# A change to a kernel

A Trainium2 kernel in raw Bass. Each change is traced through the code before it is run; then its result is given, and at the end why.

## The inputs

From the reference program:

~~~python
kernel_name = 'mk_seq_preln_d1_jaxref_r4_6a69b6'
~~~

The reference program's inputs, by name, type and shape:

~~~text
L0_attn_x: float32 [2, 1024, 512]
L0_attn_w_qkv: float32 [512, 1536]
L0_attn_w_out: float32 [512, 512]
L0_attn_decay_param: float32 [16]
L0_ffn_gate_w: float32 [512, 8]
L0_ffn_w_gate: float32 [8, 512, 352]
L0_ffn_w_up: float32 [8, 512, 352]
L0_ffn_w_down: float32 [8, 352, 512]
L0_ffn_sw_gate: float32 [512, 704]
L0_ffn_sw_up: float32 [512, 704]
L0_ffn_sw_down: float32 [704, 512]
~~~

## The kernel

This version passes the check below. Parts that the changes do not touch are left out, as marked.

~~~python
from contextlib import ExitStack
import concourse.bass as bass
from concourse import mybir
P = 128
F32 = mybir.dt.float32
F32R = mybir.dt.float32r
F16 = mybir.dt.float16
BF16 = mybir.dt.bfloat16
I32 = mybir.dt.int32
U32 = mybir.dt.uint32
ALU = mybir.AluOpType
ACT = mybir.ActivationFunctionType
AX_X = mybir.AxisListType.X
LN_EPS = 1e-5
DEN_EPS = 1e-6
HID_SCALE = 2.0 ** -23
LN_SCALE = 2.0 ** 11
PICK_SCALE = 2.0 ** 15
def preln_decay_attention_moe(nc, x, w_qkv, w_out, decay, gate_w, w_gate, w_up, w_down,
                              sw_gate, sw_up, sw_down, out):
    B, S, D = x.shape
    T = B * S
    HEADS = decay.shape[0]
    DH = D // HEADS
    E, _, F = w_gate.shape
    KC = D // P
    NT = T // P
    BLK = 512
    TPB = BLK // P
    NB = T // BLK
    BPS = S // BLK
# ... lines 32 to 43 left out
    with ExitStack() as ctx:
        def sb(name, shape, dt=F32, stack=ctx):
            return stack.enter_context(nc.sbuf_tensor(name, shape, dt))
        def psum(name, shape, dt=F32, stack=ctx):
            return stack.enter_context(nc.psum_tensor(name, shape, dt))
# ... lines 49 to 63 left out
        SETS = E + 1
# ... lines 65 to 67 left out
        scale = sb("scale", [P, SETS, 3])
# ... lines 69 to 84 left out
        asb = lambda name, shape, dt=F32: sb(name, shape, dt, attn)
        wq_h = asb("wq_h", [P, KC, 3 * D], F32R)
        wq_l = asb("wq_l", [P, KC, 3 * D], F32R)
        wo_h = asb("wo_h", [P, KC, D], F32R)
        wo_l = asb("wo_l", [P, KC, D], F32R)
        head_of = asb("head_of", [P, DH])
        of_head = asb("of_head", [P, KC, P])
        dec = asb("dec", [P, KC])
        carry = asb("carry", [P, 2, KC])
        x_res = asb("x_res", [P, 2, D])
        stats = asb("stats", [P, 2, 6])
# ... lines 96 to 105 stand in the diff
        xnT_l = asb("xnT_l", [P, 2, KC, BLK], F32R)
        exp_z = asb("exp_z", [P, 2, BLK])
        relu_z = asb("relu_z", [P, 2, BLK])
        run_k = asb("run_k", [P, BLK])
        run_kv = asb("run_kv", [P, BLK])
        qk = asb("qk", [P, 2, BLK])
        whole = ExitStack()
        num = sb("num", [P, 2, KC, BLK], stack=whole)
# ... lines 114 to 119 stand in the diff
        xn2_hl = asb("xn2_hl", [P, 2, 2 * D], F16)
        xg_odd = asb("xg_odd", [P, 2 * KC, P], F16)
        last_raw = asb("last_raw", [P, DN])
        attn.close()
# ... lines 124 to 191 left out
        ring = [psum(f"ring{i}", [P, BLK], stack=pa) for i in range(RING)]
        ps_den = psum("ps_den", [P, BLK], stack=pa)
# ... lines 194 to 198 left out
        ps_y = psum("ps_y", [P, D], stack=pm)
        psum("ps_free", [P, 512], stack=pm)
        ps_u = psum("ps_u", [P, 512], stack=pm)
        ps_rt = psum("ps_rt", [P, 512], stack=pm)
# ... lines 203 to 211 stand in the diff
            gin1 g_mm u_mm silu_s hid_s turned_h hidTh_s hidT_s y_mm y_s yo0 yo1""".split()
        s = {n: sem(n) for n in names}
        block = ctx.enter_context(nc.Block())
        blocks = range(NB)
        chunks = range(KC)
# ... lines 217 to 232 left out
        pieces = [(E, m // HALVES, m % HALVES, raw, done) for m, (raw, done) in enumerate(zip(shared_raw, shared_done))]
# ... lines 234 to 257 left out
        def x_rows(t):
            return (x_res if t in (2, 3) else x_in)[:, t % 2, :]
        def x_loaded(t):
            return (s[f"xs{t % 2}"], 16) if t in (2, 3) else (s[f"xl{t % 2}"], 16 * (t // 2 + (t < 2)))
        def turned_x(t):
            return ps_den[:, :].rearrange("p (k q) -> p k q", k=KC) if t < TPB and t % 2 else turn[:, :, :]
        NORM_STEP = 1
        SPLIT_STEP = 9
        assert NT * 2 * E <= 512 and NORM_STEP + SHARED_PIECES < 2 * KC < SPLIT_STEP <= NB * KC - SHARED_PIECES
# ... lines 267 to 271 left out
        def bank(eng, freed_by, value):
# ... lines 273 to 275 left out
            release.append((s[freed_by], value))
# ... lines 277 to 282 left out
                    (w[OVER:P, (FC - 1) * D:DN], src[full:F, :])]
        def load_expert(eng, e):
            for dst, src in [(routed_raw[:, e, at:at + GU].rearrange("p (k f) -> p k f", f=F),
                              src[e].rearrange("(k p) f -> p k f", p=P))
# ... lines 287 to 292 stand in the diff
        @block.tensor
        def _(pe):
            def split_product(ps, pairs):
                steps = []
# ... lines 297 to 315 left out
            def turn_x1(t):
                pe.wait_ge(s["xn1"], t + 1)
                if t >= TPB:
                    turn_free()
                elif t >= 2:
                    pe.wait_ge(s["lo1"], t - 1)
                turned.append((s["lo1"], t + 1))
                for k in chunks:
                    ins = pe.transpose(turned_x(t)[:, k, :], xn[:, k * P:(k + 1) * P], ident[:, :])
                ins.then_inc(s["turned1"], 1)
            def gate_norms():
                pe.wait_ge(s["over_0"], 1)
                pe.wait_ge(s["gw_sq_s"], 1)
                pe.matmul(ps_gate[:, 0:KC * E], ones_h[:, :], gw_sq[:, :], start=True, stop=True).then_inc(s["gw_mm"], 1)
            def project(n, c, z):
                if n == 0 and c == 0:
                    pe.wait_ge(s["w_lo"], KC * {1: 1, 2: 2, 0: 3}[z])
                i = n * KC + c
                name, freed = {0: ("q", "q_act"), 1: ("k", "k_act"), 2: ("v", "kv_s")}[z]
                items[(n, c, name)] = len(release)
                ps = bank(pe, freed, i + 1)
                pairs = []
                for k in chunks:
                    cols = slice(z * D + c * P, z * D + (c + 1) * P)
                    pairs.append(((wq_h[:, k, cols], wq_l[:, k, cols]), (xnT_h[:, n % 2, k, :], xnT_l[:, n % 2, k, :])))
                split_product(ps[:, :], pairs).then_inc(s[name + "_mm"], 1)
            def sum_heads(n, c):
                i = n * KC + c
                if i == 1:
# ... lines 345 to 351 stand in the diff
            last_banks = [(turn[:, :, :].rearrange("p k q -> p (k q)"), None), (ring[1], 1), (ring[2], 2), (ring[4], 4)]
            def last_bank(c, freed_by, value):
                ps, m = last_banks[c]
                if freed_by == "a_s":
                    if m is None:
                        turn_free()
                    else:
                        pe.wait_ge(*release[ring_use(m)])
                else:
# ... lines 361 to 367 stand in the diff
                        ps = bank(pe, "a_s", n * KC + c + 1)
                    else:
                        ps = last_bank(c, "a_s", 0)
                    rows = slice(DH * c, DH * (c + 1))
                    pe.matmul(ps[:, :], of_head[rows, c, :], den[rows, :], start=True, stop=True,
                              tile_position=(DH * c, 0)).then_inc(s["ex_mm"], 1)
            def output(n, j):
                pe.wait_ge(s["al_s"], (n + 1) * KC)
                if n == 0 and j == 0:
                    pe.wait_ge(s["w_lo"], PARTS)
                if n < NB - 1:
                    items[(n, j, "out")] = len(release)
                    ps = bank(pe, "x2_s", n * TPB + j + 1)
                else:
                    ps = last_bank(j, "x2_s", 0)
                tok = slice(j * P, (j + 1) * P)
                split_product(ps[:, :], [((at_h[:, k, tok], at_l[:, n % 2, k, tok]), (wo_h[:, k, :], wo_l[:, k, :]))
                                         for k in chunks]).then_inc(s["out_mm"], 1)
            def gate(t):
# ... lines 387 to 392 left out
                for k in chunks:
                    pe.matmul(ps_gate[:, at:at + 2 * E], xg[:, k, :], gw_hl[:, k, :], start=(k == 0), stop=False)
                for k in chunks:
# ... lines 396 to 456 left out
            K, V, Q = 1, 2, 0
            for n in blocks:
                def before(step, *args):
                    if n:
                        step(n - 1, *args)
                def logits_of(j):
                    if n >= 2:
                        gate((n - 2) * TPB + j)
# ... lines 465 to 467 left out
                def next_x(j):
                    if n + 1 < NB:
                        turn_x1((n + 1) * TPB + j)
                pe.wait_ge(s["lo1"], (n + 1) * TPB)
                project(n, 0, K)
                before(sum_heads, KC - 1)
                project(n, 0, V)
                norm_step(n * KC)
                project(n, 0, Q)
                project(n, 1, K)
                if n == 0:
                    gate_norms()
# ... lines 480 to 487 stand in the diff
                project(n, 2, V)
                logits_of(2)
                sum_heads(n, 1)
                norm_step(n * KC + 2)
                next_x(1)
                project(n, 2, Q)
                next_x(2)
                logits_of(3)
                before(output, 0)
                project(n, 3, K)
                next_x(3)
                before(output, 1)
                project(n, 3, V)
                norm_step(n * KC + 3)
                before(output, 2)
                project(n, 3, Q)
                before(output, 3)
            ring_use = lambda b: max(m for m in range(len(release)) if m % RING == b)
            before_last = (NB - 2) * TPB
            last = (NB - 1) * TPB
            sum_heads(NB - 1, KC - 1)
            pe.wait_ge(s["split_s"], SHARED_PIECES)
            pe.wait_ge(*release[ring_use(0)])
            gate_w, up_w = shared_unit(0)
            gate_product(0, 0, 0, gate_w, True)
            pe.wait_ge(*release[ring_use(3)])
# ... lines 514 to 522 stand in the diff
            output(NB - 1, 1)
            gate(before_last + 3)
            output(NB - 1, 2)
            pe.wait_ge(s["x2_s"], last + 1)
            turn_hidden(0, True)
            output(NB - 1, 3)
            pe.wait_ge(s["x2_s"], last + 2)
            down_product(0, 0, shared_down(0), True, False, True)
            gate(last)
            for u in range(1, HALVES * NT):
# ... lines 533 to 543 left out
                if u == 1:
                    gate(last + 1)
                if u == 2:
                    gate(last + 2)
                    gate(last + 3)
# ... lines 549 to 573 left out
        def _(sp):
            def load_x(t):
                if t >= TPB:
                    sp.wait_ge(s["xn1"], t - 1)
                sp.dma_start(x_rows(t), xf[t * P:(t + 1) * P, :]).then_inc(x_loaded(t)[0], 16)
            def load_res(t):
                if t >= 2:
                    sp.wait_ge(s["x2_s"], t - 1)
                else:
                    sp.wait_ge(s["xn1"], TPB)
                sp.dma_start(x_res[:, t % 2, :], xf[t * P:(t + 1) * P, :]).then_inc(s[f"xr{t % 2}"], 16)
            def store_tile(t):
                sp.wait_ge(s["x2_s"], t + 1)
                if 2 <= t + 2 < NT:
                    load_res(t + 2)
                sp.dma_start(out[t * P:(t + 1) * P, :], x2[:, t % 2, :]).then_inc(s[f"x2_out{t % 2}"], 16)
            def turn_rows(t):
                sp.wait_ge(s["xn2_s"], t + 1)
                if t == 0:
                    sp.wait_ge(s["norm_mm"], SHARED_PIECES)
                if t >= 2:
                    sp.wait_ge(s["gate_mm"], t - 1)
# ... lines 596 to 601 stand in the diff
                    sp.wait_ge(s["u_mm"], HALVES * (t - 1))
                else:
                    sp.wait_ge(s["xn1"], NT)
                sp.dma_start_transpose(xT[:, t % 2], xn2_d[t * P:(t + 1) * P, :]).then_inc(s[f"xin{t % 2}"], 16)
            def turn_gathered(r, b):
                here, free = sp.to_reg(8 * (r - b) + 16), sp.to_reg(HALVES * NT + r - 1)
                sp.wait_ge(s["tables_s"], 1)
                sp.wait_ge(s[f"gin{b}"], here)
                sp.wait_ge(s["u_mm"], free)
                sp.dma_start_transpose(xT[:, b], x_job[:, b, :]).then_inc(s[f"xin{b}"], 16)
            def load_part(m):
                if m >= FREE_PARTS + 3:
                    sp.wait_ge(s["w_lo"], m - 2)
                rows = slice((m % KC) * P, (m % KC + 1) * P)
                src = w_qkv[rows, part_cols(m)] if m < QKV_PARTS else w_out[rows, :]
                sp.dma_start(raw(m), src).then_inc(raw_in(m)[0], 16)
# ... lines 618 to 621 left out
            sp.dma_start(gw[:, :, :], gate_w.rearrange("(k p) e -> p k e", p=P)).then_inc(s["gw_in"], 16)
# ... lines 623 to 632 left out
            sp.wait_ge(s["over_0"], 1)
            for dst, src in loads:
                sp.dma_start(dst, src).then_inc(s["shared_in"], 16)
            for m in range(QKV_PARTS + 1, PARTS):
                load_part(m)
            for n in range(NB + 2):
                for j in (0, 1):
                    if n and n + 1 < NB:
                        load_x((n + 1) * TPB + j)
                if n >= 2:
# ... lines 643 to 648 stand in the diff
                    turn_rows((n - 2) * TPB + 3)
                if n + 1 < NB:
                    load_x((n + 1) * TPB + 3)
                if n == NB - 1:
                    turn_tile(0)
                    turn_tile(1)
                for j in (0, 1):
                    if 1 <= n <= NB:
                        store_tile((n - 1) * TPB + j)
                        turn_rows((n - 1) * TPB + j)
                if n == NB:
# ... lines 660 to 662 left out
            for r in range(2):
                sp.wait_ge(s[f"gin{r}"], 16)
                sp.wait_ge(s["u_mm"], HALVES * (NT - 1 + r))
                sp.dma_start_transpose(xT[:, r], x_job[:, r, :]).then_inc(s[f"xin{r}"], 16)
            with sp.Fori(1, (JOBS - 1) // 2) as i:
# ... lines 668 to 670 left out
            for q in range(2):
                sp.wait_ge(s[f"yo{q}"], 16 * ((NT + JOBS - 1 - q) // 2 + 1))
        @block.gpsimd
        def _(pool):
            step = [0]
            def const(ins):
                step[0] += 1
                ins.then_inc(s["cst_a"], 1)
                pool.wait_ge(s["cst_a"], step[0])
            def band(ap, pattern, base, mult):
                const(pool.affine_select(out=ap, in_=ap, compare_op=ALU.is_ge, fill=0.0, base=base,
                                         pattern=pattern, channel_multiplier=mult))
            const(pool.memset(ident[:, :], 0.0))
            const(pool.affine_select(out=ident[:, :], in_=ident[:, :], compare_op=ALU.not_equal, fill=1.0,
# ... lines 685 to 702 stand in the diff
                pool.dma_start(dec[g * DH:(g + 1) * DH, :], bass.AP(decay.tensor, g, [[0, DH], [P // DH, KC]]),
                               allow_slow_non_contiguous=True).then_inc(s["dec_in"], 16)
            const(pool.memset(head_of[:, :], 1.0))
            band(head_of[:, :], [[-DH, DH]], 0, 1)
            band(head_of[:, :], [[DH, DH]], DH - 1, -1)
# ... lines 708 to 711 left out
            band(of_head[:, :, :], [[DH * DH, KC], [1, P]], 0, -DH)
            band(of_head[:, :, :], [[-DH * DH, KC], [-1, P]], DH - 1, DH)
            pool.nop().then_inc(s["consts"], 1)
            for n in range(NB + 2):
# ... lines 716 to 718 left out
                if n + 1 < NB:
                    for t in range(TPB):
                        rstd_1((n + 1) * TPB + t)
                for t in (0, 1):
                    if 1 <= n <= NB:
# ... lines 724 to 733 left out
            for ap, pat, b0, mult in ((iota_e, [[1, E]], 0, 0), (iota_j, [[1, JW]], 0, 0),
                                      (iota_p, [[1, P]], 0, 0), (token_1, [[0, TOPK], [P, NT]], 1, 1),
                                      (spare, [[0, 1]], T + 1, 1)):
                const(pool.iota(ap[:], pattern=pat, base=b0, channel_multiplier=mult,
# ... lines 738 to 790 left out
        def _(act):
            def hi_x(t):
                act.wait_ge(s["turned1"], t + 1)
                if t >= 2 * TPB:
                    act.wait_ge(s["q_mm"], KC * (t // TPB - 1))
                n, j = t // TPB, t % TPB
                act.copy(xnT_h[:, n % 2, :, j * P:(j + 1) * P], turned_x(t)).then_inc(s["hi1"], 1)
            def hi_w(m):
                act.wait_ge(*raw_in(m))
                act.copy(part_of(m, wq_h, wo_h), raw(m)).then_inc(s["w_hi"], 1)
            def phi_parts(n, c, which):
                i = n * KC + c
                item = k_item if which == 0 else q_item
                act.wait_ge(s["k_mm" if which == 0 else "q_mm"], i + 1)
                if i:
                    act.wait_ge(s["phik_s" if which == 0 else "num_s"], i)
                z = ring[item(n, c) % RING]
                act.activation(exp_z[:, which, :], z[:, :], ACT.Exp)
                act.activation(relu_z[:, which, :], z[:, :], ACT.Relu)\
                    .then_inc(s["k_act" if which == 0 else "q_act"], 1)
            def hi_a(n, c):
                i = n * KC + c
                act.wait_ge(s["a_s"], i + 1)
# ... lines 814 to 820 stand in the diff
                    act.wait_ge(s[f"xg{t % 2}"], 16 * (t // 2))
                act.copy(xn2_hl[:, t % 2, 0:D], xn2[:, :]).then_inc(s["hi2_s"], 1)
            def square(m):
                x, kind, h, w, done = pieces[m]
# ... lines 825 to 834 left out
            def upper(m):
                x, kind, h, w, done = pieces[m]
# ... lines 837 to 842 left out
                act.activation(done[:, 0:n], w, ACT.Copy, scale=scale[:, x, kind:kind + 1])\
                    .then_inc(s["upper_s"], 1)
            for t in range(TPB):
                hi_x(t)
# ... lines 847 to 849 left out
            act.wait_ge(s["dec_in"], 16 * (P // DH))
            act.activation(dec[:, :], dec[:, :], ACT.Exp, scale=-1.0).then_inc(s["dec_e"], 1)
            act.wait_ge(s["gw_in"], 16)
            def hi_gate():
                act.wait_ge(s["gw_set"], 5)
                act.activation(gw_hl[:, :, 0:E], gw[:, :, :], ACT.Copy, scale=gw_scale[:, 0:1]).then_inc(s["gw_h_s"], 1)
            def gate_silu(u, by, first=False):
                act.wait_ge(s["g_mm"], u + 1)
                if not first:
                    act.wait_ge(s["hid_s"], u)
                act.activation(silu[:, :], ps_g[:, 0:F], ACT.Silu, scale=by).then_inc(s["silu_s"], 1)
            def upper_hidT(u, first=False):
                act.wait_ge(s["turned_h"], u + 1)
                act.copy(hidT[:, 0], turn_h[:, 0:FC, :]).then_inc(s["hidTh_s"], 1)
            def move_y(t, b, first=False):
# ... lines 865 to 867 left out
                act.activation(y_job[:, b, :], ps_y[:, :], ACT.Copy, scale=y_scale[:, E:E + 1])\
# ... lines 869 to 873 left out
                    square(i - NORM_STEP)
                if 0 <= i - SPLIT_STEP < SHARED_PIECES:
                    upper(i - SPLIT_STEP)
# ... lines 877 to 928 stand in the diff
                if u + 1 < HALVES * NT:
                    gate_silu(u + 1, shared_by)
                else:
                    act.wait_ge(s["tables_s"], 2)
                    gate_silu(u + 1, job_silu[:, 0:1])
# ... lines 934 to 947 left out
            def job_step(r, b, ahead=2):
                u = HALVES * NT + r
                if ahead >= 1:
                    gate_silu(u + 1, job_silu[:, bass.ds(r + 1, 1)])
# ... lines 952 to 959 left out
        def _(dve):
# ... lines 961 to 964 left out
                dve.wait_ge(s["d_route"], loc[0])
            def stats_x(t):
                b = t % 2
                dve.wait_ge(*x_loaded(t))
                if t >= 2:
                    dve.wait_ge(s["xn1"], t - 1)
                dve.bn_stats(stats[:, b, :], x_rows(t)).then_inc(s["stat1"], 1)
                dve.wait_ge(s["stat1"], t + 1)
                dve.bn_aggr(mean_var[:, b, :], stats[:, b, :]).then_inc(s["var1"], 1)
            def norm_x(t):
                b = t % 2
                dve.wait_ge(s["var1"], t + 1)
                dve.wait_ge(s["rstd1"], t + 1)
                if t:
                    dve.wait_ge(s["turned1"], t)
                dve.tensor_scalar(xn[:, :], x_rows(t), mean_var[:, b, 0:1], rstd[:, b:b + 1],
                                  ALU.subtract, ALU.mult).then_inc(s["xn1"], 1)
            def lo_x(t):
                n, j = t // TPB, t % TPB
                at = (slice(None), n % 2, slice(None), slice(j * P, (j + 1) * P))
                dve.wait_ge(s["hi1"], t + 1)
                dve.tensor_tensor(xnT_l[at], turned_x(t), xnT_h[at].bitcast(F32), ALU.subtract)\
                    .then_inc(s["lo1"], 1)
            def lo_w(m):
# ... lines 989 to 1001 stand in the diff
                dve.wait_ge(s["phik_s"], i + 1)
                dve.wait_ge(s["v_mm"], i + 1)
                dve.tensor_tensor(run_kv[:, :], run_k[:, :], ring[v_item(n, c) % RING][:, :], ALU.mult)\
# ... lines 1005 to 1011 stand in the diff
                dve.tensor_tensor_scan(run_kv[:, :], dcol, run_kv[:, :], 0.0 if start else carry[:, 1, c:c + 1],
                                       ALU.mult, ALU.add).then_inc(s["skv_s"], 1)
            def query(n, c):
                i = n * KC + c
                dve.wait_ge(s["q_act"], i + 1)
                phi_q = relu_z[:, 1, :]
# ... lines 1018 to 1040 stand in the diff
                for c in chunks:
                    i = n * KC + c
                    dve.wait_ge(s["ex_mm"], i + 1)
                    dve.wait_ge(s["num_s"], i + 1)
                    a = num[:, n % 2, c, :]
                    dve.tensor_tensor(a, a, last_bank(c) if n == NB - 1 else ring[items[(n, c, "ex")] % RING][:, :], ALU.mult).then_inc(s["a_s"], 1)
            def lo_a(n):
                for c in chunks:
                    i = n * KC + c
                    dve.wait_ge(s["ah_s"], i + 1)
                    a = num[:, n % 2, c, :]
                    dve.tensor_tensor(at_l[:, n % 2, c, :], a, at_h[:, c, :].bitcast(F32), ALU.subtract)\
                        .then_inc(s["al_s"], 1)
            def residual(t):
                b = t % 2
                dve.wait_ge(s["out_mm"], t + 1)
                dve.wait_ge(*tile_sem("xr", t))
                if t >= 2:
                    dve.wait_ge(s[f"x2_out{b}"], 16 * (t // 2))
                    dve.wait_ge(s["norm2_s"], t - 1)
                n, j = t // TPB, t % TPB
                dve.tensor_tensor(x2[:, b, :], last_bank(j) if n == NB - 1 else ring[items[(n, j, "out")] % RING][:, :], x_res[:, b, :], ALU.add)\
                    .then_inc(s["x2_s"], 1)
                dve.wait_ge(s["x2_s"], t + 1)
# ... lines 1065 to 1078 stand in the diff
                dve.tensor_tensor(hl[:, D:2 * D], xn2[:, :], hl[:, 0:D], ALU.subtract).then_inc(s["xn2_s"], 1)
            def rest_hidT(u):
                dve.wait_ge(s["hidTh_s"], u + 1)
                dve.tensor_tensor(hidT[:, 1], turn_h[:, 0:FC, :], hidT[:, 0], ALU.subtract).then_inc(s["hidT_s"], 1)
            def hidden(u, by, first=False):
# ... lines 1084 to 1087 left out
                dve.scalar_tensor_tensor(out=hid[:, :], in0=ps_u[:, 0:F], scalar=by, in1=silu[:, :],
                                         op0=ALU.mult, op1=ALU.mult).then_inc(s["hid_s"], 1)
# ... lines 1090 to 1099 left out
            def column_max(m):
                x, kind, h, w, done = pieces[m]
# ... lines 1102 to 1104 left out
            def set_scales(x, n):
                dve.wait_ge(s["max_s"], SHARED_PIECES + 3 * (n - 1))
                big, he, sc, un = col_max[:, x, :], half_exp[:, x, :], scale[:, x, :], unscale[:, x, :]
# ... lines 1108 to 1113 left out
                set_link(dve.tensor_scalar(bits(un), bits(un), 1 << 23, None, ALU.mult))
                set_link(dve.tensor_scalar(bits(sc), bits(un), -1, (127 + 127) << 23, ALU.mult, ALU.add))
                dve.tensor_scalar(silu_scale[:, x:x + 1], un[:, 0:1], 1.0 / LN_SCALE, None, ALU.mult)
                dve.tensor_scalar(hid_scale[:, x:x + 1], sc[:, 0:1], HID_SCALE / LN_SCALE, None, ALU.mult)
                set_link(dve.tensor_scalar(y_scale[:, x:x + 1], un[:, 0:1], un[:, 1:2], 1.0 / HID_SCALE,
                                           ALU.mult, ALU.mult))
                dve.tensor_tensor(y_scale[:, x:x + 1], y_scale[:, x:x + 1], un[:, 2:3], ALU.mult)\
                    .then_inc(s["set_s"], 1)
                dve.wait_ge(s["set_s"], n)
            def split(m):
                x, kind, h, w, done = pieces[m]
                n = w.shape[1]
                dve.wait_ge(s["upper_s"], m + 1)
                dve.scalar_tensor_tensor(out=done[:, n:2 * n], in0=w, scalar=scale[:, x, kind:kind + 1],
                                         in1=done[:, 0:n], op0=ALU.mult, op1=ALU.subtract).then_inc(s["split_s"], 1)
# ... lines 1129 to 1149 left out
            dve.reciprocal(dec[:, :], dec[:, :]).then_inc(s["dec_ok"], 1)
# ... lines 1151 to 1153 left out
            dve.tensor_tensor(gw_sq[:, :], gw_flat, gw_flat, ALU.mult).then_inc(s["gw_sq_s"], 1)
            def gate_scale():
                bits = lambda ap: ap.bitcast(I32)
                steps = [0]
                def gw_link(ins):
                    steps[0] += 1
                    ins.then_inc(s["gw_set"], 1)
                    dve.wait_ge(s["gw_set"], steps[0])
                dve.wait_ge(s["gw_mm"], 1)
# ... lines 1163 to 1165 left out
                gw_link(dve.tensor_scalar(bits(gw_un[:, :]), bits(gw_un[:, :]), 1 << 23, None, ALU.mult))
                gw_link(dve.tensor_scalar(bits(gw_scale[:, :]), bits(gw_un[:, :]), -1, (127 + 127) << 23, ALU.mult, ALU.add))
                gw_link(dve.tensor_scalar(logit_un[:, :], gw_un[:, :], 1.0 / LN_SCALE, None, ALU.mult))
            def lo_gate():
                dve.wait_ge(s["gw_h_s"], 1)
                dve.scalar_tensor_tensor(out=gw_hl[:, :, E:2 * E], in0=gw[:, :, :], scalar=gw_scale[:, 0:1],
                                         in1=gw_hl[:, :, 0:E], op0=ALU.mult, op1=ALU.subtract).then_inc(s["gw_l_s"], 1)
            for n in blocks:
                def before(step, *args):
                    if n:
                        step(n - 1, *args)
                def tile_before(step, j, ago=1):
                    if n >= ago:
                        step((n - ago) * TPB + j)
                def next_x(step, j):
                    if n + 1 < NB:
                        step((n + 1) * TPB + j)
# ... lines 1183 to 1188 left out
                    if 0 <= m + 1 < SHARED_PIECES:
                        fold(m + 1)
                    if m == SHARED_PIECES - 1:
                        set_scales(E, 1)
# ... lines 1193 to 1270 stand in the diff
            wide = lambda ap: ap.unsqueeze(2).broadcast_to([P, NT, E])
            def softmax_in():
                dve.wait_ge(s["gate_mm"], NT)
                both = ps_gate[:, 0:NT * 2 * E].rearrange("p (t e) -> p t e", e=2 * E)
                dve.tensor_scalar(logits[:, :, :], both[:, :, E:2 * E], logit_un[:, 0:1], None, ALU.mult)\
# ... lines 1276 to 1278 left out
                link(dve.scalar_tensor_tensor(out=logits[:, :, :], in0=both[:, :, 0:E], scalar=logit_un[:, 0:1],
                                              in1=logits[:, :, :], op0=ALU.mult, op1=ALU.add))
                link(dve.tensor_reduce(row_a[:, :], logits[:, :, :], AX_X, ALU.max))
                dve.tensor_tensor(tab_a[:, :, :], logits[:, :, :], wide(row_a[:, :]), ALU.subtract)\
                    .then_inc(s["rt_exp_in"], 1)
            def softmax_out():
                dve.wait_ge(s["rt_exp"], 1)
                link(dve.tensor_reduce(row_a[:, :], tab_a[:, :, :], AX_X, ALU.add))
                link(dve.reciprocal(row_b[:, :], row_a[:, :]))
                link(dve.tensor_tensor(score[:, :, :], tab_a[:, :, :], wide(row_b[:, :]), ALU.mult))
# ... lines 1289 to 1296 left out
            def picks():
                dve.wait_ge(s["cst_b"], 1)
                link(dve.tensor_scalar(choice_w[:, :, :], top[:, :, 0:TOPK].rearrange("p t k -> p k t"), PICK_SCALE,
                                       None, ALU.mult))
# ... lines 1301 to 1303 left out
                dve.tensor_tensor(entry[:, :, 2], weights, entry[:, :, 1], ALU.subtract)
# ... lines 1305 to 1310 left out
            def first_slots():
# ... lines 1312 to 1315 left out
                link(dve.tensor_tensor_scan(flat(upto[:, :, :]), flat(not_first[:, :, :]), flat(count[:, :, :]), 0.0,
                                            ALU.mult, ALU.add))
# ... lines 1318 to 1367 left out
            def of_jobs(out_ap, values, done):
# ... lines 1369 to 1372 left out
                dve.wait_ge(s["tables_s"], done)
            def job_weights():
                of_jobs(job_y, y_scale, 4)
                dve.tensor_tensor(job_y[:, :], job_y[:, :], job_w[:, :], ALU.mult).then_inc(s["tables_s"], 1)
# ... lines 1377 to 1419 left out
def kernel(**inputs):
# ... lines 1421 to 1426 left out
    for name in _INS:
        a = _np.ascontiguousarray(inputs[name])
        arrays[f"in_{name}_dram"] = a
        args.append(nc.dram_tensor(f"in_{name}_dram", a.shape, _mybir.dt.from_np(a.dtype), kind="ExternalInput").ap())
    B, S, D = inputs['L0_attn_x'].shape
    args.append(nc.dram_tensor("out_dram", (B * S + 128, D), _mybir.dt.float32, kind="ExternalOutput").ap())
# ... lines 1433 to 1435 left out
~~~

## The check

Each version is built for the chip and then run in the instruction-level simulator with its race detector on. The run must end, and the outputs must be finite and agree with the reference within bounds. A version can fail by a data race, a semaphore race, a deadlock, NaN or inf, wrong values, a read of memory that it has not written, or a refusal by the build. The simulator fills memory that was never written with NaN and refuses most reads of bytes that still belong to an earlier tile.

## Change 1, to the kernel above

~~~diff
--- before.py
+++ after.py
@@ -96,10 +96,12 @@
         mean_var = asb("mean_var", [P, 2, 2])
         var_eps = asb("var_eps", [P, 2])
         rstd = asb("rstd", [P, 2])
+        shift = asb("shift", [P, 2])
         stats2 = asb("stats2", [P, 2, 6])
         mean_var2 = asb("mean_var2", [P, 2, 2])
         var_eps2 = asb("var_eps2", [P, 2])
         rstd2 = asb("rstd2", [P, 2])
+        shift2 = asb("shift2", [P, 2])
         neg_half = asb("neg_half", [P, 1])
         xn = asb("xn", [P, D])
         xnT_h = asb("xnT_h", [P, 2, KC, BLK], F32R)
@@ -114,6 +116,8 @@
         whole.close()
         at_l = asb("at_l", [P, 2, KC, BLK], F32R)
         den = asb("den", [P, BLK])
+        FOLD = P // HEADS
+        den_fold = asb("den_fold", [P, BLK // FOLD])
         at_h = asb("at_h", [P, KC, BLK], F32R)
         x2 = asb("x2", [P, 2, D])
         xn2 = asb("xn2", [P, D])
@@ -203,9 +207,9 @@
         ps_norm = psum("ps_norm", [P, 512], stack=pm)
         pm.close()
         names = """wk0 wk1 wk2 wk3 wk4 wk5 wk6 wk7 w_in0 w_in1 w_in2 w_hi w_lo consts dec_in dec_e dec_1 dec_ok gw_in
-            xl0 xl1 xs0 xs1 stat1 var1 veps1 rstd1 xn1 turned1 hi1 lo1 k_mm v_mm q_mm k_act q_act
-            phik_s kv_s sk_s skv_s carry_s phiq_s qk_s num_s den_mm den_max rden_s ex_mm a_s ah_s
-            al_s out_mm xr0 xr1 x2_s stat2 var2 veps2 rstd2_s norm2_s hi2_s xn2_s xg0 xg1 gw_sq_s gw_mm gw_set
+            xl0 xl1 xs0 xs1 stat1 var1 veps1 rstd1 shift1 xn1 turned1 hi1 lo1 k_mm v_mm q_mm k_act q_act
+            phik_s kv_s sk_s skv_s carry_s phiq_s qk_s num_s den_mm den_raw den_in den_max rden_s den_out ex_mm a_s ah_s
+            al_s out_mm xr0 xr1 x2_s stat2 var2 veps2 rstd2_s shift2_s norm2_s hi2_s xn2_s xg0 xg1 gw_sq_s gw_mm gw_set
             gw_h_s gw_l_s gate_mm logit_s x2_out0 x2_out1 xn2_out0 xn2_out1 pad_out cst_a cst_b shared_in
             over_0 w0 w1 w2 w3 w4 w5 w6 w7 square_s fold_s norm_mm max_s set_s upper_s split_s
             d_set d_route rt_exp rt_exp_in picked_s hot_s route_mm tables_s xin0 xin1 gin0
@@ -287,6 +291,8 @@
                              for at, src in ((GATE_AT, w_gate), (UP_AT, w_up))]\
                     + down_parts(routed_raw[:, e, DOWN_AT:EXPERT], w_down[e]):
                 eng.dma_start(dst, src).then_inc(s[f"w{e}"], 16)
+        head_rows = lambda c: den[DH * c:DH * c + HEADS // KC, :]
+        folded_rows = lambda c: den_fold[DH * c:DH * (c + 1), :]
         def stores_done(eng):
             for name in ("x2_out0", "x2_out1", "xn2_out0", "xn2_out1"):
                 eng.wait_ge(s[name], 8 * NT)
@@ -345,7 +351,7 @@
                     pe.wait_ge(s["consts"], 2)
                 pe.wait_ge(s["qk_s"], i + 1)
                 if n and c == 1:
-                    pe.wait_ge(s["den_max"], n)
+                    pe.wait_ge(s["den_raw"], n)
                 for cc in (c - 1, c):
                     pe.matmul(ps_den[DH * cc:DH * (cc + 1), :], head_of[:, :], qk[:, cc % 2, :],
                               start=True, stop=True, tile_position=(0, DH * cc)).then_inc(s["den_mm"], 1)
@@ -361,7 +367,7 @@
                     pe.wait_ge(s["a_s"], (NB - 1) * KC + c + 1)
                 return ps
             def expand(n):
-                pe.wait_ge(s["rden_s"], n + 1)
+                pe.wait_ge(s["den_out"], 16 * KC * (n + 1))
                 for c in chunks:
                     if n < NB - 1:
                         items[(n, c, "ex")] = len(release)
@@ -480,8 +486,8 @@
                 logits_of(0)
                 project(n, 1, V)
                 norm_step(n * KC + 1)
+                project(n, 1, Q)
                 before(expand)
-                project(n, 1, Q)
                 logits_of(1)
                 project(n, 2, K)
                 next_x(0)
@@ -514,9 +520,9 @@
             up_product(0, 0, up_w, True)
             gate(before_last)
             gate(before_last + 1)
-            expand(NB - 1)
             gate_w, up_w = shared_unit(1)
             gate_product(1, 0, 0, gate_w)
+            expand(NB - 1)
             up_product(1, 0, up_w)
             gate(before_last + 2)
             output(NB - 1, 0)
@@ -596,6 +602,10 @@
                 sp.dma_start_transpose((xg_even if t % 2 == 0 else xg_odd)[:, :, :], xn2_hl[:, t % 2, :])\
                     .then_inc(s[f"xg{t % 2}"], 16)
                 sp.dma_start(xn2_d[t * P:(t + 1) * P, :], xn2_hl[:, t % 2, :]).then_inc(s[f"xn2_out{t % 2}"], 16)
+            def spread_den(n):
+                sp.wait_ge(s["rden_s"], n + 1)
+                for c in chunks:
+                    sp.dma_start(head_rows(c), folded_rows(c)).then_inc(s["den_out"], 16)
             def turn_tile(t):
                 sp.wait_ge(*tile_sem("xn2_out", t))
                 if t >= 2:
@@ -643,6 +653,8 @@
                     store_tile((n - 2) * TPB + 2)
                     turn_rows((n - 2) * TPB + 2)
                     store_tile((n - 2) * TPB + 3)
+                if 1 <= n <= NB:
+                    spread_den(n - 1)
                 if n + 1 < NB:
                     load_x((n + 1) * TPB + 2)
                 if n >= 2:
@@ -685,18 +697,21 @@
                                      base=0, pattern=[[-1, P]], channel_multiplier=1))
             const(pool.memset(neg_half[:, :], -0.5))
             pool.nop().then_inc(s["consts"], 1)
-            def rstd_of(mv, ve, rs, gate, value, got, done, by=1.0):
+            def rstd_of(mean, mv, ve, rs, sh, gate, value, got, done, shifted, by=1.0):
                 pool.wait_ge(s[gate], value)
                 pool.tensor_scalar(ve, mv, LN_EPS, by, ALU.add, ALU.mult).then_inc(s[got], 1)
                 pool.wait_ge(s[got], value)
                 pool.tensor_tensor(rs, ve, neg_half[:, :], ALU.pow).then_inc(s[done], 1)
+                pool.wait_ge(s[done], value)
+                pool.tensor_scalar(sh, mean, rs, -1.0, ALU.mult, ALU.mult).then_inc(s[shifted], 1)
             def rstd_1(t):
                 b = t % 2
-                rstd_of(mean_var[:, b, 1:2], var_eps[:, b:b + 1], rstd[:, b:b + 1], "var1", t + 1, "veps1", "rstd1")
+                rstd_of(mean_var[:, b, 0:1], mean_var[:, b, 1:2], var_eps[:, b:b + 1], rstd[:, b:b + 1],
+                        shift[:, b:b + 1], "var1", t + 1, "veps1", "rstd1", "shift1")
             def rstd_2(t):
                 b = t % 2
-                rstd_of(mean_var2[:, b, 1:2], var_eps2[:, b:b + 1], rstd2[:, b:b + 1], "var2", t + 1, "veps2",
-                        "rstd2_s", LN_SCALE ** -2)
+                rstd_of(mean_var2[:, b, 0:1], mean_var2[:, b, 1:2], var_eps2[:, b:b + 1], rstd2[:, b:b + 1],
+                        shift2[:, b:b + 1], "var2", t + 1, "veps2", "rstd2_s", "shift2_s", LN_SCALE ** -2)
             for t in range(TPB):
                 rstd_1(t)
             for g in range(P // DH):
@@ -814,7 +829,36 @@
                 if n:
                     act.wait_ge(s["out_mm"], n * TPB)
                 act.copy(at_h[:, c, :], num[:, n % 2, c, :]).then_inc(s["ah_s"], 1)
-            def hi_2(t):
+            def norm_x(t):
+                b = t % 2
+                act.wait_ge(s["shift1"], t + 1)
+                act.wait_ge(s["turned1"], t)
+                act.activation(xn[:, :], x_rows(t), ACT.Identity, bias=shift[:, b:b + 1], scale=rstd[:, b:b + 1])\
+                    .then_inc(s["xn1"], 1)
+            def copy_den(n):
+                act.wait_ge(s["den_mm"], (n + 1) * KC)
+                if n:
+                    act.wait_ge(s["ex_mm"], n * KC)
+                act.copy(den[:, :], ps_den[:, :]).then_inc(s["den_raw"], 1)
+                act.wait_ge(s["den_raw"], n + 1)
+                if n:
+                    act.wait_ge(s["den_out"], 16 * KC * n)
+                for c in chunks:
+                    act.dma_start(folded_rows(c), head_rows(c)).then_inc(s["den_in"], 16)
+            def carry_states(n, c):
+                if (n + 1) % BPS:
+                    i = n * KC + c
+                    act.wait_ge(s["sk_s"], i + 1)
+                    act.copy(carry[:, 0, c:c + 1], run_k[:, BLK - 1:BLK])
+                    act.wait_ge(s["skv_s"], i + 1)
+                    act.copy(carry[:, 1, c:c + 1], run_kv[:, BLK - 1:BLK]).then_inc(s["carry_s"], 1)
+            def rows_2(t):
+                b = t % 2
+                act.wait_ge(s["shift2_s"], t + 1)
+                if t:
+                    act.wait_ge(s["xn2_s"], t)
+                act.activation(xn2[:, :], x2[:, b, :], ACT.Identity, bias=shift2[:, b:b + 1], scale=rstd2[:, b:b + 1])\
+                    .then_inc(s["norm2_s"], 1)
                 act.wait_ge(s["norm2_s"], t + 1)
                 if t >= 2:
                     act.wait_ge(s[f"xn2_out{t % 2}"], 16 * (t // 2))
@@ -877,52 +921,62 @@
             for n in blocks:
                 def rows_before(j, ago):
                     if n >= ago:
-                        hi_2((n - ago) * TPB + j)
+                        rows_2((n - ago) * TPB + j)
+                def next_x(step, j):
+                    if n + 1 < NB:
+                        step((n + 1) * TPB + j)
                 phi_parts(n, 0, 0)
-                rows_before(1, 2)
+                if n:
+                    copy_den(n - 1)
+                rows_before(2, 2)
                 phi_parts(n, 0, 1)
-                rows_before(2, 2)
+                carry_states(n, 0)
+                rows_before(3, 2)
                 piece_step(n * KC)
                 phi_parts(n, 1, 0)
-                rows_before(3, 2)
+                next_x(norm_x, 0)
+                phi_parts(n, 1, 1)
+                carry_states(n, 1)
                 if n:
                     for c in chunks:
                         hi_a(n - 1, c)
-                phi_parts(n, 1, 1)
                 piece_step(n * KC + 1)
                 if n == 0:
                     hi_gate()
                 phi_parts(n, 2, 0)
-                def next_x(j):
-                    if n + 1 < NB:
-                        hi_x((n + 1) * TPB + j)
-                next_x(0)
-                next_x(1)
+                next_x(hi_x, 0)
+                next_x(norm_x, 1)
+                next_x(hi_x, 1)
+                next_x(norm_x, 2)
                 phi_parts(n, 2, 1)
-                next_x(2)
+                carry_states(n, 2)
+                next_x(hi_x, 2)
+                next_x(norm_x, 3)
                 piece_step(n * KC + 2)
                 phi_parts(n, 3, 0)
-                next_x(3)
+                next_x(hi_x, 3)
                 rows_before(0, 1)
                 phi_parts(n, 3, 1)
+                carry_states(n, 3)
                 piece_step(n * KC + 3)
+                rows_before(1, 1)
             shared_by = silu_scale[:, E:E + 1]
             before_last = (NB - 2) * TPB
             last = (NB - 1) * TPB
-            hi_2(before_last + 1)
+            copy_den(NB - 1)
             gate_silu(0, shared_by, True)
-            hi_2(before_last + 2)
+            rows_2(before_last + 2)
+            gate_silu(1, shared_by)
+            rows_2(before_last + 3)
             for c in chunks:
                 hi_a(NB - 1, c)
-            hi_2(before_last + 3)
-            gate_silu(1, shared_by)
-            hi_2(last)
+            rows_2(last)
             upper_hidT(0)
-            hi_2(last + 1)
+            rows_2(last + 1)
             gate_silu(2, shared_by)
-            hi_2(last + 2)
+            rows_2(last + 2)
             upper_hidT(1)
-            hi_2(last + 3)
+            rows_2(last + 3)
             move_y(0, 0, first=True)
             for u in range(2, HALVES * NT):
                 t, half = u // 2, u % 2
@@ -989,13 +1043,15 @@
                 dve.wait_ge(s["w_hi"], m + 1)
                 dve.tensor_tensor(part_of(m, wq_l, wo_l), raw(m), part_of(m, wq_h, wo_h).bitcast(F32), ALU.subtract)\
                     .then_inc(s["w_lo"], 1)
+            def carried(i):
+                return sum((j // KC + 1) % BPS != 0 for j in range(i))
             def states(n, c):
                 i = n * KC + c
                 dcol = dec[:, c:c + 1].broadcast_to([P, BLK])
                 if i:
                     for name in ("kv_s", "sk_s", "skv_s", "qk_s", "num_s"):
                         dve.wait_ge(s[name], i)
-                    dve.wait_ge(s["carry_s"], 2 * i)
+                    dve.wait_ge(s["carry_s"], carried(i))
                 dve.wait_ge(s["k_act"], i + 1)
                 dve.scalar_tensor_tensor(out=run_k[:, :], in0=exp_z[:, 0, :], scalar=1.0, in1=relu_z[:, 0, :],
                                          op0=ALU.min, op1=ALU.add).then_inc(s["phik_s"], 1)
@@ -1005,7 +1061,7 @@
                     .then_inc(s["kv_s"], 1)
                 start = n % BPS == 0
                 if not start:
-                    dve.wait_ge(s["carry_s"], 2 * (i - KC + 1))
+                    dve.wait_ge(s["carry_s"], carried(i - KC + 1))
                 dve.tensor_tensor_scan(run_k[:, :], dcol, run_k[:, :], 0.0 if start else carry[:, 0, c:c + 1],
                                        ALU.mult, ALU.add).then_inc(s["sk_s"], 1)
                 dve.wait_ge(s["kv_s"], i + 1)
@@ -1018,23 +1074,19 @@
                 dve.scalar_tensor_tensor(out=phi_q, in0=exp_z[:, 1, :], scalar=1.0, in1=phi_q,
                                          op0=ALU.min, op1=ALU.add).then_inc(s["phiq_s"], 1)
                 dve.wait_ge(s["sk_s"], i + 1)
-                dve.tensor_copy(carry[:, 0, c:c + 1], run_k[:, BLK - 1:BLK]).then_inc(s["carry_s"], 1)
                 dve.wait_ge(s["phiq_s"], i + 1)
                 if i >= 2:
                     dve.wait_ge(s["den_mm"], i - 1)
                 dve.tensor_tensor(qk[:, c % 2, :], phi_q, run_k[:, :], ALU.mult).then_inc(s["qk_s"], 1)
                 dve.wait_ge(s["skv_s"], i + 1)
-                dve.tensor_copy(carry[:, 1, c:c + 1], run_kv[:, BLK - 1:BLK]).then_inc(s["carry_s"], 1)
                 if n >= 2:
                     dve.wait_ge(s["out_mm"], (n - 1) * TPB)
                 dve.tensor_tensor(num[:, n % 2, c, :], phi_q, run_kv[:, :], ALU.mult).then_inc(s["num_s"], 1)
-            def denominators(n):
-                dve.wait_ge(s["den_mm"], (n + 1) * KC)
-                if n:
-                    dve.wait_ge(s["ex_mm"], n * KC)
-                dve.tensor_scalar(den[:, :], ps_den[:, :], DEN_EPS, None, ALU.max).then_inc(s["den_max"], 1)
+            def invert_den(n):
+                dve.wait_ge(s["den_in"], 16 * KC * (n + 1))
+                dve.tensor_scalar(den_fold[:, :], den_fold[:, :], DEN_EPS, None, ALU.max).then_inc(s["den_max"], 1)
                 dve.wait_ge(s["den_max"], n + 1)
-                dve.reciprocal(den[:, :], den[:, :]).then_inc(s["rden_s"], 1)
+                dve.reciprocal(den_fold[:, :], den_fold[:, :]).then_inc(s["rden_s"], 1)
             def last_bank(c):
                 return (turn[:, :, :].rearrange("p k q -> p (k q)"), ring[1][:, :], ring[2][:, :], ring[4][:, :])[c]
             def divide(n):
@@ -1065,14 +1117,6 @@
                 dve.bn_stats(stats2[:, b, :], x2[:, b, :]).then_inc(s["stat2"], 1)
                 dve.wait_ge(s["stat2"], t + 1)
                 dve.bn_aggr(mean_var2[:, b, :], stats2[:, b, :]).then_inc(s["var2"], 1)
-            def norm_2(t):
-                b = t % 2
-                dve.wait_ge(s["var2"], t + 1)
-                dve.wait_ge(s["rstd2_s"], t + 1)
-                if t:
-                    dve.wait_ge(s["xn2_s"], t)
-                dve.tensor_scalar(xn2[:, :], x2[:, b, :], mean_var2[:, b, 0:1], rstd2[:, b:b + 1],
-                                  ALU.subtract, ALU.mult).then_inc(s["norm2_s"], 1)
             def lo_2(t):
                 dve.wait_ge(s["hi2_s"], t + 1)
                 hl = xn2_hl[:, t % 2, :]
@@ -1193,78 +1237,63 @@
                 def split_step(i):
                     if 0 <= i - SPLIT_STEP < SHARED_PIECES:
                         split(i - SPLIT_STEP)
-                before(denominators)
                 states(n, 0)
-                tile_before(lo_2, 1, 2)
-                tile_before(norm_2, 2, 2)
+                tile_before(lo_2, 2, 2)
                 tile_before(residual, 3, 2)
+                before(invert_den)
                 query(n, 0)
-                tile_before(lo_2, 2, 2)
                 max_step(n * KC)
                 next_x(stats_x, 0)
                 next_x(stats_x, 1)
-                tile_before(norm_2, 3, 2)
                 states(n, 1)
+                tile_before(lo_2, 3, 2)
                 if n == 0:
                     gate_scale()
-                next_x(norm_x, 0)
-                tile_before(lo_2, 3, 2)
                 before(divide)
                 split_step(n * KC)
                 query(n, 1)
                 max_step(n * KC + 1)
+                next_x(stats_x, 2)
                 before(lo_a)
+                states(n, 2)
                 next_x(lo_x, 0)
-                next_x(norm_x, 1)
-                next_x(stats_x, 2)
-                states(n, 2)
+                next_x(stats_x, 3)
                 next_x(lo_x, 1)
-                next_x(norm_x, 2)
-                next_x(stats_x, 3)
-                next_x(lo_x, 2)
-                next_x(norm_x, 3)
                 split_step(n * KC + 1)
                 query(n, 2)
                 if n == 0:
                     lo_gate()
                 max_step(n * KC + 2)
-                next_x(lo_x, 3)
+                next_x(lo_x, 2)
                 tile_before(residual, 0)
                 states(n, 3)
-                tile_before(norm_2, 0)
+                next_x(lo_x, 3)
                 tile_before(residual, 1)
                 split_step(n * KC + 2)
                 tile_before(lo_2, 0)
                 query(n, 3)
                 max_step(n * KC + 3)
                 split_step(n * KC + 3)
-                tile_before(norm_2, 1)
                 tile_before(residual, 2)
+                tile_before(lo_2, 1)
             t = (NB - 2) * TPB
             shared_by = hid_scale[:, E:E + 1]
-            denominators(NB - 1)
-            lo_2(t + 1)
             hidden(0, shared_by, True)
-            norm_2(t + 2)
             residual(t + 3)
+            invert_den(NB - 1)
+            lo_2(t + 2)
             divide(NB - 1)
-            lo_2(t + 2)
-            norm_2(t + 3)
+            lo_2(t + 3)
             lo_a(NB - 1)
-            lo_2(t + 3)
             residual(t + 4)
-            norm_2(t + 4)
             residual(t + 5)
             lo_2(t + 4)
-            norm_2(t + 5)
             hidden(1, shared_by)
             residual(t + 6)
             rest_hidT(0)
             lo_2(t + 5)
-            norm_2(t + 6)
             residual(t + 7)
             lo_2(t + 6)
-            norm_2(t + 7)
             rest_hidT(1)
             lo_2(t + 7)
             hidden(2, shared_by)
~~~

### Trace

1. The diff, in order.
- SBUF: adds `shift`, `shift2` ([P,2]) and `den_fold` ([P, BLK//FOLD]).
- Semaphores: adds `shift1`, `den_raw`, `den_in`, `den_out`, `shift2_s`.
- Helpers: `head_rows(c)`, `folded_rows(c)`.
- PE: `sum_heads` waits `den_raw`; `expand` waits `den_out`; `project(n,1,Q)` goes before `expand`; the last `expand` follows `gate_product(1)`.
- SP: `spread_den` sends four DMAs from `den_fold` to `den`.
- Pool: `rstd_of` gains a third instruction, reading `mean` and `rs`, writing `sh`.
- ACT: gains `norm_x`, `copy_den`, `carry_states`, `rows_2`, and a new order.
- DVE: carry copies and `norm_2` go, `denominators` becomes `invert_den`, carry waits use `carried(i)`, and the loop is reordered.

2. Shapes. One output row fills a bank and matmul tiles start at `DH*cc`, which fits D=512, KC=4, DH=32, HEADS=16. `FOLD`=8, so `den_fold` is [128,64]. `head_rows(1)` is partitions 32..35 by 512, 2048 elements; `folded_rows(1)` is 32..63 by 64, also 2048. Row r, column q goes to partition 8r+q//64, and the return copy has the inverse order. The counts match. Whether the DMA builder takes unequal shapes is not printed; the Trainium skill does not say. Some build risk remains.

3. Are the other 28 rows of each `den` quadrant sound? `head_of` is one only where j=p//32, so columns 4..31 are zero and `ps_den` rows 4..31 are written as zero. `act.copy(den[:, :], ps_den[:, :])` writes all 128 rows, and `of_head` is zero on those rows. Zero times zero is finite, so no NaN arises.

4. The den chain, n=0: `den_mm`≥4, copy, `den_raw`=1, four DMAs to `den_in`=64, max, reciprocal, `rden_s`=1, four DMAs to `den_out`=64, `expand(0)` at ≥64. For n=1 the copy waits `ex_mm`≥4, and the fold DMA waits `den_out`≥64 before reuse. Each DMA wait asks the full total of the group, and the next group starts only after the previous total, so the Trainium skill's warning (DMA: why a DMA increments by 16) about one DMA's increments filling another's count does not bite. PE reuse of `ps_den` waits `den_raw`≥n. Closed.

5. Carry. `carried(i)` counts j<i whose block is not the last of a sequence; ACT increments once for exactly those. ACT copies column 0 after `sk_s`, column 1 after `skv_s`, and only the second increments, covering the first on ACT's FIFO. DVE overwrites `run_k` in `states` after `carry_s`≥`carried(i)`. Reading `carry` one block later waits `carried(i-KC+1)`, which includes i-KC. Ordered both ways.

6. Ring order. Middle-block bank uses are K0 V0 Q0 K1 V1 Q1 ex0..ex3 K2 V2 Q2 out0 K3 and so on. If the ring has five banks (RING's definition is left out), ex3 waits V1's `kv_s`, from `states(n,1)`, which DVE issues before `divide`; V2 waits ex0's `a_s`. `states(n,1)` needs carry (n,0), which ACT issues after `phi_parts(n,0,1)`. No cycle.

7. Could SP hold up `spread_den`? In block n it sits behind `turn_rows((n-2)*4+2)` and `store_tile((n-2)*4+3)`. These need `lo_2` of tile 2 and `residual` of tile 3, both issued by DVE before `invert_den(n-1)`. `gate_mm`≥t-1 needs `logits_of(0)`, before `expand` on PE. In the tail `turn_rows(before_last+2)` needs `lo_2(t+2)`, after `invert_den` but before `divide`, and `gate(before_last)` precedes `expand`. It drains.

8. ACT's next-tile chain: `norm_x` for tile 1 waits `turned1` of tile 0, which PE issues after `project(n,2,K)`; `hi_x(1)` waits for PE's `next_x(1)`, which needs `sum_heads(n,1)` and so `query(n,1)`, fed by the earlier `phi_parts(n,1,1)`. `stats_x(3)` needs `load_x(3)`, which needs `norm_x(1)` on ACT. That needs only `hi_x(0)` before it. No cycle.

9. Statistics of the second norm: `residual(t)` rewrites `mean_var2[b]` after `norm2_s`≥t-1. Every `norm2_s` comes from ACT after `shift2_s`≥t+1, so Pool has finished its read of the mean. `rstd2` and `shift2` are rewritten only after `var2`. Closed for every tile.

10. The same question for the first norm. ACT's `norm_x` waits `shift1`, and serves t≥4 through `next_x`. Tiles 0..3 have no ACT `norm_x`; ACT's start shows `hi_x(t)`, and the retained DVE `norm_x` is the only printed definition that can supply `xn1` 1..4. It still says `dve.wait_ge(s["rstd1"], t + 1)`, with no `shift1`. Pool's new `pool.tensor_scalar(sh, mean, rs, -1.0, ...)` starts after `rstd1` and reads `mean_var[:, 0, 0:1]` for t=0.

11. What holds back the next writer? `stats_x(2)` waits `xn1`≥1, then `bn_aggr(mean_var[:, 0, :])`. `xn1`=1 proves `rstd1`≥1, not `shift1`≥1. Pool's read of mean 0 and DVE's rewrite therefore have no direct edge. An indirect edge exists only if DVE already passed `norm_x(1)`: `rstd1`≥2 is raised by a Pool instruction behind shift(0), if Pool completion is in order. That needs a strictly serial prologue: stats(t) after norm(t-1). Any prologue that computes statistics one tile ahead, which the two-slot buffers invite, leaves shift(0) against aggr(2) open. DVE's prologue lines are left out.

12. Tile 3 against tile 5: `stats_x(5)` waits `xn1`≥4, proving `rstd1`≥4 only; shift(3) reads `mean_var[:, 1, 0:1]` after that. An indirect path runs through the `dec` DMA, issued from Pool after shift(3), then `dec_in`, ACT's exp and DVE's reciprocal. It rests on issue order, with no wait on shift(3); the Trainium skill's GPSIMD page warns that consecutive Pool instructions are no barrier between cores. This edge is weak too.

13. Does `xn1` with two incrementing engines race? ACT's first `norm_x(4)` waits `turned1`≥4, which follows DVE's fourth increment. Ordered. `load_x` waits still cover the ACT read.

14. Legality: the Pool operands are SBUF; ACT's Identity takes [P,1] bias and scale; PSUM is read by ACT only. SBUF growth is small. How the left-out later buffers overlay the attention region cannot be checked.

15. Weighing. The den, carry and second-norm handoffs close. The weak place is the retained DVE `norm_x`, which releases `mean_var` on `rstd1` while Pool has gained a later read of it. The forecast is a data race on `mean_var` in the first tiles, possible rather than certain because a serial prologue would order most of it. The DMA shape change is a smaller doubt.

Verdict before the run: it fails with a data race (chance of passing: 45 in 100).

### Result

The version failed with a data race.

~~~text
RaceCondition: Single-core race (core 0)
WRITE(mean_var) without proper synchronization with prior op READ(mean_var) which is Pool instruction #11, but this WRITE is only synchronized with Pool instructions through #10.
Prior Instruction I-4092 :  PL TensorScalarPtr wait:S[rstd1]>=1 out=[dt.float32@shift_set:[[2, 128], [1, 1]]] in=[dt.float32@mean_var_set:[[4, 128], [1, 1]], dt.float32@rstd_set:[[2, 128], [1, 1]], -1] op0=AluOpType.mult reverse0=False op1=AluOpType.mult reverse1=False apply_transpose=False is_tensor_scalar_addr=False is_scalar_tensor_tensor=False is_tensor_tensor_scan=False negate_second_output=False  update:S[shift1]++1
Current Instruction I-5787 : DVE BNStatsAggregate wait:S[stat1]>=3 out=[dt.float32@mean_var_set:[[4, 128], [1, 2]]] in=[dt.float32@stats_set:[[12, 128], [1, 6]]]  update:S[var1]++1
~~~

## Trying a fix

Step 11 found it: Pool instruction #11, waiting `rstd1`>=1, is shift(0) reading `mean_var`; the writer, waiting `stat1`>=3, is `bn_aggr` of tile 2, covered only through #10. DVE's `norm_x` must wait `shift1`, which also closes step 12's weak edge for tile 3.

~~~diff
--- before.py
+++ after.py
@@ -1029,5 +1029,5 @@
                 b = t % 2
                 dve.wait_ge(s["var1"], t + 1)
-                dve.wait_ge(s["rstd1"], t + 1)
+                dve.wait_ge(s["shift1"], t + 1)
                 if t:
                     dve.wait_ge(s["turned1"], t)
~~~

`shift1` at t+1 follows both Pool's read of the mean and `rstd1`, so DVE passes it before `xn1` releases the slot to `stats_x(t+2)`. Pool waits on nothing new, so no cycle appears, and later `shift1` increments follow the counted ones. ACT's later tiles already wait `shift1`. What remains is a hidden second fault: the unequal DMA shapes, or a left-out overlay shifted by the new buffers. Passing is likely. Chance of passing: 85 in 100.

The patched version passed the check.

The run confirms that `shift1` in DVE's `norm_x` closes the reported race and that nothing the check can see lies behind it; it was not run on a chip. The patch is a cure, and the tile 3 edge was never tested alone. DVE's `norm_x` of a tile can no longer run beside Pool's shift of the same tile. That DVE serves tiles 0 to 3 is inferred, because its prologue is left out. The forecast's unequal DMA shapes had already passed the build; the pass clears their values too.

## Why change 1 failed

Before the change, Pool read only the variance, ahead of `veps1` and so of `rstd1`. DVE itself read the mean, ahead of `xn1`. Those waits then covered every reader; the added read of the mean comes after `rstd1`.

The rule comes from the message and from the Trainium skill's overview: engines run independently, and unsynchronised access to the same memory is a real hazard. A chip could therefore read tile 2's mean into tile 0's shift. That timing is not run. As printed, `shift` itself feeds ACT's `norm_x` only from tile 4 on, so damage from tile 0's value would be overwritten, unless left-out lines read it.

The trace in hindsight. Step 11 decided it. It rested on left-out prologue lines; the message shows that the `bn_aggr` of tile 2 is ordered after no Pool instruction later than #10.

Step 8 is false: "needs only `hi_x(0)` before it". ACT also has `phi_parts(n, 1, 1)`, `carry_states(n, 1)`, the `hi_a` calls and `phi_parts(n, 2, 0)` between its first and second `norm_x`, and the second waits on `shift1` and `turned1`. Step 14's "PSUM is read by ACT only" holds for the added instructions alone: DVE still reads PSUM in `states`, `lo_x`, `divide` and `residual`.

The build reached simulation, so step 2's unequal DMA shapes were accepted. The patched version settles the deadlock and space doubts of steps 6, 7, 8 and 14 for the checker. Step 12's second weak edge, tile 3 against tile 5, is covered in the patched version, where `norm_x(3)` waits `shift1`≥4 before it raises `xn1` to 4. Whether it would have been flagged alone is not run.

To carry over. When another engine gains a later read of a reused slot, check that the slot's next writer is ordered after that read, directly or through a chain of waits; a count raised by the instruction before the read does not show that the read is done. Check the first tiles apart where another engine serves them.
